# A change to a kernel

A Trainium2 kernel in Tile. Each change is traced through the code before it is run; then its result is given, and at the end why.

## The inputs

From the reference program:

~~~python
kernel_name = 'mk_prb_d2_jaxref_r4_18b752'
~~~

The reference program's inputs, by name, type and shape:

~~~text
L0_attn_x: float32 [8, 512, 256]
L0_attn_W_DKV: float32 [256, 64]
L0_attn_W_UK: float32 [64, 256]
L0_attn_W_UV: float32 [64, 256]
L0_attn_W_UQ: float32 [256, 256]
L0_attn_W_O: float32 [256, 256]
L0_ffn_w1_w: float32 [1024, 256]
L0_ffn_w1_s: float32 [1024]
L0_ffn_w2_w: float32 [1024, 256]
L0_ffn_w2_s: float32 [1024]
L0_ffn_h1_w: float32 [1024, 1024]
L0_ffn_h1_s: float32 [1024]
L0_ffn_h2_w: float32 [1024, 1024]
L0_ffn_h2_s: float32 [1024]
L0_ffn_w3_w: float32 [256, 1024]
L0_ffn_w3_s: float32 [256]
L1_attn_Wqkv: float32 [768, 256]
L1_attn_Wout: float32 [256, 256]
L1_attn_Wpos: float32 [16, 4]
L1_attn_coeffs: float32 [4, 101]
L1_ffn_controller: float32 [256, 16, 4]
L1_ffn_f1: float32 [256, 16, 4, 64]
L1_ffn_f2: float32 [16, 4, 64, 256]
L1_ffn_bias: float32 [16, 4, 64]
~~~

## The kernel

This version passes the check below. Parts that the changes do not touch are left out, as marked.

~~~python
from collections import deque
from contextlib import ExitStack
import numpy as np
import concourse.bass as bass
import concourse.tile as tile
from concourse import mybir
from concourse._compat import with_exitstack
from concourse.masks import make_identity
F32 = mybir.dt.float32
F32R = mybir.dt.float32r
I32 = mybir.dt.int32
BF16 = mybir.dt.bfloat16
AF = mybir.ActivationFunctionType
ALU = mybir.AluOpType
AX = mybir.AxisListType
PSUM = bass.MemoryType.PSUM
DRAM = bass.MemoryType.DRAM
P = 128
B, S, D = 8, 512, 256
NT = B * S // P
TPB = S // P
H, HD = 16, 16
LAT = 64
HID = 1024
NO = HID // P
NTAP, NFILT, RES = 101, 4, 128
ES, ESZ, NE = 64, 64, 16
SKEW = 896
BIG = 1e30
EPS = 1e-5
# ... lines 31 to 33 left out
C_CAUSAL = 26
C_ALL = 538
def shape_constants():
# ... lines 37 to 45 left out
    at = idx[None, :] - np.arange(NTAP)[:, None]
    ramp = np.zeros((NTAP, 2 * S), np.float32)
# ... lines 48 to 50 left out
def block_kernel(ctx: ExitStack, tc: tile.TileContext, a: dict, out: bass.AP):
    nc = tc.nc
    cpool = ctx.enter_context(tc.tile_pool(name="const", bufs=1))
    dram = ctx.enter_context(tc.tile_pool(name="dram", bufs=1, space=DRAM))
    turn = [0]
    def evacuate(dst, src):
        turn[0] ^= 1
        if turn[0]:
# ... lines 59 to 64 stand in the diff
        nc.sync.dma_start(to[b], tokens(src, b))
    def leave_x(b, dst):
        nc.sync.dma_start(tokens(dst, b), x[b])
    def tokens(src, b):
        if src.shape[1] == D:
            return src[b * S : (b + 1) * S, :].rearrange("(t p) d -> p t d", p=P)
        return src[b * P : (b + 1) * P, :].rearrange("p (t d) -> p t d", d=D)
    x1d = dram.tile([B * P, TPB * D], F32, name="x1d")
    x2d = dram.tile([B * P, TPB * D], F32, name="x2d")
# ... lines 74 to 76 left out
    xt1d = dram.tile([B * P, 2 * S], F32, name="xt1d")
    cst = cpool.tile([P, C_CAUSAL], F32, name="cst")
    nc.scalar.dma_start(cst, a["cst"][:, :C_CAUSAL])
    ident = cpool.tile([P, P], F32, name="ident")
    make_identity(nc, ident)
    def load_k(pool, name, width, eng, k=D):
        t = pool.tile([P, k // P, width], F32, name=name)
        eng.dma_start(t, a[name].rearrange("(k p) n -> p k n", p=P))
        return t
# ... lines 86 to 116 stand in the diff
        for _ in transpose_steps(srcs, dst, psum, tag, evacuate):
            pass
    def transpose_steps(srcs, dst, psum, tag, evacuate):
        for i in range(0, len(srcs), 2):
# ... lines 121 to 127 stand in the diff
                ps.rearrange("p d j q -> p d (j q)"),
            )
            yield
    ROW_M = 96
    def split(pool, ps, scale, dst, reverse, bufs):
# ... lines 133 to 143 stand in the diff
    qd1, kd1 = in_dram("qd1"), in_dram("kd1")
    ready1 = set()
    ORDERED = {
        mybir.EngineType.PE,
        mybir.EngineType.DVE,
        mybir.EngineType.Activation,
# ... lines 150 to 169 stand in the diff
            self.prp = pool("prep", 2)
            self.cnp = pool("cn", cn_bufs)
            self.stacks = []
            for i in range(stacks):
                qs = self.fixed.tile([P, 4, S], F32R, name=f"qs{i}")
                ks = self.fixed.tile([P, 4, S], F32R, name=f"ks{i}")
                self.stacks.append((qs, ks))
            self.vst = []
            for i in range(2):
                self.vst.append(self.fixed.tile([P, 4, TPB, 4, 2 * HD], F32, name=f"vst{i}"))
            self.qd, self.kd = qd, kd
# ... lines 181 to 187 stand in the diff
            self.prompt = deque()
            self.tasks = deque()
# ... lines 190 to 201 stand in the diff
                v_ps.rearrange("p j (g r e) -> p j g r e", g=4, e=HD),
            )
        def load(self, t):
            if t >= len(self.order):
                return
            b, g = self.order[t]
            assert (b, g // 2) in self.ready
            if 0 < t < len(self.stacks):
                self.clear(t)
            qs, ks = self.stacks[t % len(self.stacks)]
            rows = slice(g % 2 * 8 * HD, (g % 2 + 1) * 8 * HD)
            q = self.qd[b, g // 2][rows, :].rearrange("(r p) t -> p r t", p=2 * HD)
            k = self.kd[b, g // 2][rows, :].rearrange("(r p) t -> p r t", p=2 * HD)
            for i in range(2):
                nc.sync.dma_start(qs[32 * i : 32 * i + 32].bitcast(F32), q)
            nc.sync.dma_start(ks[0:32].bitcast(F32), k)
            nc.sync.dma_start(ks[32:48].bitcast(F32), k[16:32])
            nc.sync.dma_start(ks[48:64].bitcast(F32), k[0:16])
            least = self.work.tile([P, TPB, 4], F32, tag="least", name="least", bufs=3)
            self.jobs[t] = {"qs": qs, "ks": ks, "v": self.vst[b % len(self.vst)][:, g], "least": least, "p": {}}
        def first(self, s, r):
            t, c = divmod(s, 4)
            job = self.jobs[t]
# ... lines 225 to 231 stand in the diff
                start=True,
                stop=True,
            )
            if self.causal:
                add = self.mask[:, 384 - c * P :]
# ... lines 237 to 265 stand in the diff
            base = min(lo, 256)
            if r == 0:
                job["p"][j] = self.pts.tile([P, 4, S], F32, tag="pt", name="pt")
            pt = job["p"][j]
            pair = base == 256
# ... lines 271 to 302 stand in the diff
                    compare_op=ALU.is_ge,
                    fill=0.0,
# ... lines 305 to 313 stand in the diff
            lo = j * P if self.causal else 0
# ... lines 315 to 321 stand in the diff
                    start=(j == 0),
                    stop=(j == 3),
# ... lines 324 to 348 stand in the diff
                ALU.mult,
            )
# ... lines 351 to 376 stand in the diff
                            start=(d == 0),
# ... lines 378 to 446 stand in the diff
            done()
        yield
    def prep1(b, xn, pools, psum, tag, wqkv, bufs, evacuate):
        for t in range(TPB):
            normalise(1, b, t, xn[:, t, :], xn)
            if t % 2:
# ... lines 453 to 466 stand in the diff
                yield from project(
                    pools[1],
                    psum,
                    tag,
                    [(wqkv[:, k, cols], xt[:, k, :]) for k in range(2)],
                    scale,
                    dst[b, m],
                    (lambda: ready1.add((b, m))) if kind else None,
                    not kind,
                    bufs,
                )
    vbias = dram.tile([H, 2 * S], F32, name="vbias")
    with ExitStack() as layer0:
        wpool = layer0.enter_context(tc.tile_pool(name="ffw", bufs=1))
# ... lines 481 to 496 stand in the diff
                for r in range(0, k // P, rows):
# ... lines 498 to 588 stand in the diff
                    att.keep_v(b, t, v_ps)
                    yield
            def looks_once():
                next(looks, None)
                yield
            def extra0(t):
                if t < 0:
                    fetch_x(xpool, 0, a["x"])
                    fetch_x(xpool, 1, a["x"])
# ... lines 598 to 609 stand in the diff
                    att.prompt.append(looks_once())
            att = Attention(
# ... lines 612 to 618 stand in the diff
                None,
                wo,
# ... lines 621 to 624 left out
            with tc.manual_schedule(engines=ORDERED):
                att.run(extra0)
                assert next(looks, None) is None
        def feed_forward(fast):
            WT = F32R if fast else F32
            with ExitStack() as st:
# ... lines 631 to 634 left out
                ps_f = st.enter_context(tc.tile_pool(name="ps_f", bufs=6, space=PSUM))
                ps_o = st.enter_context(tc.tile_pool(name="ps_o", bufs=2, space=PSUM))
# ... lines 637 to 672 left out
                for b in range(B):
# ... lines 674 to 708 left out
                    for t in range(TPB):
                        rows = slice(t * P, (t + 1) * P)
                        ps = ps_o.tile([P, D], F32, tag="o", name="ffo")
# ... lines 712 to 717 left out
                assert next(ahead, None) is None
        differ = nc.values_load(flag[0:1, 0:1], min_val=0, max_val=4095)
# ... lines 720 to 723 left out
    with ExitStack() as st:
        att1 = Attention(
# ... lines 726 to 732 stand in the diff
            lambda g, r, c: bias[4 * g + r][:, c * P : c * P + S],
            None,
            lambda b: fetch_x(xpool, b, x2d),
# ... lines 736 to 738 left out
        lpool = st.enter_context(tc.tile_pool(name="l1", bufs=1))
        xpool = st.enter_context(tc.tile_pool(name="x1", bufs=1))
        bpool = st.enter_context(tc.tile_pool(name="bias", bufs=1))
        wqkv = load_k(lpool, "wqkvT", 3 * D, nc.scalar)
        wout = load_k(lpool, "woutT", D, nc.scalar)
        att1.w_out = wout
        bias = {}
        def load_bias(heads):
            for h in heads:
                bias[h] = bpool.tile([P, SKEW], F32, name=f"bias{h}")
                row = vbias[h : h + 1, 0:1]
                nc.sync.dma_start(bias[h], bass.AP(row.tensor, row.offset, [[1, P], [1, SKEW]]))
                yield
# ... lines 752 to 771 stand in the diff
                            start=(k == 0),
# ... lines 773 to 779 stand in the diff
            if t < 0:
                att1.ready = ready1
                return
            if t == 0:
                for _ in load_bias(range(4)):
                    pass
# ... lines 786 to 799 stand in the diff
    NP = ES // 2
    with ExitStack() as st:
        pool = lambda name, bufs, **k: st.enter_context(tc.tile_pool(name=name, bufs=bufs, **k))
# ... lines 803 to 805 left out
        ps_a = pool("ps_a", 3, space=PSUM)
        ps_b = pool("ps_b", 3, space=PSUM)
        ps_c = pool("ps_c", 2, space=PSUM)
        def fetch_xn(b):
            t = work.tile([P, TPB, D], F32, tag="xn", name="xn1")
# ... lines 811 to 813 left out
            t = work.tile([P, 2, S], F32, tag="xt", name="xt")
# ... lines 815 to 890 left out
                hi = work.tile([P, D], F32R, tag="hi", name="hi", bufs=2)
                nc.scalar.copy(hi, xn[:, t, :])
                lo = work.tile([P, D], F32R, tag="lo", name="lo", bufs=2)
# ... lines 894 to 934 left out
        NR, NH = 4, 16
# ... lines 936 to 1016 left out
    cst, ramp = shape_constants()
# ... lines 1018 to 1046 left out
    arrays, args = {}, {}
# ... lines 1048 to 1050 left out
        args[name] = nc.dram_tensor(f"in_{name}", v.shape, mybir.dt.from_np(v.dtype), kind="ExternalInput").ap()
# ... lines 1052 to 1056 left out
~~~

## The check

Each version is built for the chip and then run in the instruction-level simulator with its race detector on. The run must end, and the outputs must be finite and agree with the reference within bounds. A version can fail by a data race, a semaphore race, a deadlock, NaN or inf, wrong values, a read of memory that it has not written, or a refusal by the build. The simulator fills memory that was never written with NaN and refuses most reads of bytes that still belong to an earlier tile. Tile gives a tile its slot at its first write; tiles of one tag take their slots in the order in which the code first writes them, while other ready work may be reordered; a deadlock over slots is found when the kernel is built.

## Change 1, to the kernel above

~~~diff
--- before.py
+++ after.py
@@ -59,6 +59,49 @@
             nc.vector.tensor_copy(dst, src)
         else:
             nc.scalar.copy(dst, src)
+    clock = {"PE": 0.0, "DVE": 0.0, "ACT": 0.0, "POOL": 0.0}
+    touched = set()
+    HANDOVER = 0.3
+    def columns_of(ap):
+        n = 1
+        for d in ap.shape[1:]:
+            n *= d
+        return n
+    def takes(engine, op, out, k):
+        if engine == "PE":
+            if op == "transpose":
+                return 0.15
+            n = columns_of(k["rhs"]) * (1 if k["rhs"].dtype == F32R else 4)
+            return 0.013 + n / 2400 * (0.25 if k["lhsT"].shape[-1] == 2 * HD else 1)
+        n = columns_of(out)
+        if engine == "DVE":
+            return 0.08 + n / 960
+        if engine == "ACT":
+            return 0.45 if op == "dma_start" else 0.12 + n / 1220
+        return 0.1 if op == "dma_start" else 0.2 + n / (470 if op == "tensor_tensor" else 4700 / 4)
+    def queue(engine, cost, after=0.0):
+        clock[engine] = max(clock[engine], after) + cost
+        touched.add(engine)
+        return clock[engine]
+    class Timed:
+        def __init__(self, engine, name):
+            self.engine, self.name, self.after = engine, name, 0.0
+        def __getattr__(self, op):
+            f = getattr(self.engine, op)
+            def issue(*args, **k):
+                out = k.get("out", args[0] if args else None)
+                if op == "tensor_tensor_reduce":
+                    out = args[1]
+                queue(self.name, takes(self.name, op, out, k), self.after)
+                self.after = 0.0
+                return f(*args, **k)
+            return issue
+    T_, V_, A_, G_ = (Timed(e, n) for e, n in ((nc.tensor, "PE"), (nc.vector, "DVE"), (nc.scalar, "ACT"), (nc.gpsimd, "POOL")))
+    def evacuate_soon(dst, src):
+        if clock["DVE"] < clock["ACT"]:
+            V_.tensor_copy(dst, src)
+        else:
+            A_.copy(dst, src)
     x = {}
     def fetch_x(pool, b, src, tag="x", to=x):
         to[b] = pool.tile([P, TPB, D], F32, tag=tag, name="x")
@@ -86,31 +129,31 @@
     mv = cpool.tile([P, 2, NT, 2], F32, name="mv")
     rstd = cpool.tile([P, 2, NT], F32, name="rstd")
     power = cpool.tile([P, TPB], F32, name="power")
-    nc.gpsimd.memset(power, -0.5)
+    G_.memset(power, -0.5)
     def norm_stats(layer, b, pool):
         for _ in norm_steps(layer, b, pool):
             pass
     def norm_steps(layer, b, pool):
         for t in range(TPB):
             st = pool.tile([P, 6], F32, tag="bn", name="bn")
-            nc.vector.bn_stats(st, x[b][:, t, :])
-            nc.vector.bn_aggr(mv[:, layer, b * TPB + t, :], st)
+            V_.bn_stats(st, x[b][:, t, :])
+            V_.bn_aggr(mv[:, layer, b * TPB + t, :], st)
             if t % 2:
                 yield
         ve = pool.tile([P, TPB], F32, tag="ve", name="ve")
-        nc.vector.tensor_scalar_add(ve, mv[:, layer, b * TPB : (b + 1) * TPB, 1], EPS)
+        V_.tensor_scalar_add(ve, mv[:, layer, b * TPB : (b + 1) * TPB, 1], EPS)
         yield
         r0 = pool.tile([P, TPB], F32, tag="r0", name="r0")
-        nc.gpsimd.tensor_tensor(r0, ve, power, ALU.pow)
+        G_.tensor_tensor(r0, ve, power, ALU.pow)
         yield
         r2 = pool.tile([P, TPB], F32, tag="r2", name="r2")
-        nc.vector.tensor_mul(r2, r0, r0)
-        nc.vector.tensor_mul(r2, r2, ve)
-        nc.vector.tensor_scalar(r2, r2, -0.5, 1.5, ALU.mult, ALU.add)
-        nc.vector.tensor_mul(rstd[:, layer, b * TPB : (b + 1) * TPB], r0, r2)
+        V_.tensor_mul(r2, r0, r0)
+        V_.tensor_mul(r2, r2, ve)
+        V_.tensor_scalar(r2, r2, -0.5, 1.5, ALU.mult, ALU.add)
+        V_.tensor_mul(rstd[:, layer, b * TPB : (b + 1) * TPB], r0, r2)
     def normalise(layer, b, t, dst, src=None):
         i = b * TPB + t
-        nc.vector.tensor_scalar(
+        V_.tensor_scalar(
             dst, (x[b] if src is None else src)[:, t, :], mv[:, layer, i, 0:1], rstd[:, layer, i : i + 1], ALU.subtract, ALU.mult
         )
     def transpose_tiles(srcs, dst, psum, tag):
@@ -121,7 +164,7 @@
             ps = psum.tile([P, 2, 2, P], F32, tag=tag, name="xT_ps")
             for j in range(2):
                 for d in range(2):
-                    nc.tensor.transpose(ps[:, d, j, :], srcs[i + j][:, d * P : (d + 1) * P], ident)
+                    T_.transpose(ps[:, d, j, :], srcs[i + j][:, d * P : (d + 1) * P], ident)
             yield
             evacuate(
                 dst[:, :, i * P : (i + 2) * P],
@@ -133,11 +176,11 @@
         rows = dst.rearrange("(h l i) t -> l h i t", l=2, i=HD)
         way = slice(None, None, -1) if reverse else slice(None)
         hi = pool.tile([P, S], F32R, tag="hi", name="hi", bufs=bufs)
-        nc.scalar.activation(hi[:, way], ps, AF.Copy, scale=scale)
+        A_.activation(hi[:, way], ps, AF.Copy, scale=scale)
         nc.sync.dma_start(rows[0], hi.bitcast(F32))
         yield
         lo = pool.tile([P, S], F32R, tag="lo", name="lo", bufs=bufs)
-        nc.vector.scalar_tensor_tensor(lo[:, way], ps, scale, hi[:, way].bitcast(F32), ALU.mult, ALU.subtract)
+        V_.scalar_tensor_tensor(lo[:, way], ps, scale, hi[:, way].bitcast(F32), ALU.mult, ALU.subtract)
         nc.sync.dma_start(rows[1], lo.bitcast(F32))
     def in_dram(name):
         return {(b, m): dram.tile([2 * P, S], F32, name=f"{name}_{b}_{m}") for b in range(B) for m in range(2)}
@@ -150,20 +193,18 @@
         mybir.EngineType.Pool,
         mybir.EngineType.SP,
     }
-    def pause():
-        for _ in range(2):
-            yield
     class Attention:
-        def __init__(self, st, causal, order, lag, stacks, qd, kd, bias_of, w_out, fetch, done, cn_bufs):
-            self.when = (0, 0) if causal else (1, 1)
-            self.late = (1, 3) if causal else (2, 0)
-            self.causal, self.order, self.lag, self.bias_of = causal, order, lag, bias_of
+        def __init__(self, st, causal, order, stacks, qd, kd, bias_of, w_out, fetch, done, cn_bufs):
+            self.load_from = 0 if causal else 5
+            self.lead, self.feed = 40, 1.0
+            self.causal, self.order, self.bias_of = causal, order, bias_of
             self.w_out, self.fetch, self.done = w_out, fetch, done
             pool = lambda name, bufs, **k: st.enter_context(tc.tile_pool(name=name, bufs=bufs, **k))
             self.ps_s = pool("ps_s", 3, space=PSUM)
             self.ps_t = pool("ps_t", 2, space=PSUM)
             self.ps_c = pool("ps_c", 1, space=PSUM)
-            self.ps_m = pool("ps_m", 2, space=PSUM)
+            self.ps_m = pool("ps_m", 1, space=PSUM)
+            self.ps_k = pool("ps_k", 1, space=PSUM)
             self.fixed = pool("stacks", 1)
             self.work = pool("aw", 2)
             self.pts = pool("pts", 3)
@@ -181,7 +222,7 @@
             self.jobs = {}
             if causal:
                 self.mask = self.fixed.tile([P, S], F32, name="mask")
-                nc.scalar.dma_start(self.mask, a["cst"][:, C_CAUSAL:])
+                A_.dma_start(self.mask, a["cst"][:, C_CAUSAL:])
             self.cn, self.cnT = {}, {}
             self.ready = set()
             self.taken = set()
@@ -190,12 +231,12 @@
             self.spare = deque()
         def clear(self, i):
             qs, ks = self.stacks[i]
-            nc.gpsimd.memset(qs[64:, :, :].bitcast(F32), 0.0)
-            nc.gpsimd.memset(ks[64:, :, :].bitcast(F32), 0.0)
-            nc.gpsimd.memset(ks[ROW_M : ROW_M + 2, :, :].bitcast(F32), -1.0)
+            G_.memset(qs[64:, :, :].bitcast(F32), 0.0)
+            G_.memset(ks[64:, :, :].bitcast(F32), 0.0)
+            G_.memset(ks[ROW_M : ROW_M + 2, :, :].bitcast(F32), -1.0)
             if i < len(self.vst):
-                nc.gpsimd.memset(self.vst[i], 1.0)
-        def keep_v(self, b, t, v_ps, copy=nc.vector.tensor_copy):
+                G_.memset(self.vst[i], 1.0)
+        def keep_v(self, b, t, v_ps, copy=V_.tensor_copy):
             assert b < len(self.vst) or (b - len(self.vst), 3) in self.taken
             copy(
                 self.vst[b % len(self.vst)][:, :, t : t + 2, :, :HD].rearrange("p g j r e -> p j g r e"),
@@ -225,7 +266,7 @@
             width = (c + 1) * P if self.causal else S
             n = max(width, 256)
             ps = self.ps_s.tile([P, S], F32, tag="s", name="s_ps")
-            nc.tensor.matmul(
+            T_.matmul(
                 ps[:, :n],
                 lhsT=job["qs"][:ROW_M, r, c * P : (c + 1) * P],
                 rhs=job["ks"][:ROW_M, r, :n],
@@ -237,29 +278,32 @@
             else:
                 add = self.bias_of(self.order[t][1], r, c)
             junk = self.work.tile([P, S], F32, tag="junk", name="junk")
-            nc.vector.tensor_tensor_reduce(
+            V_.tensor_tensor_reduce(
                 junk[:, :width], ps[:, :width], add, 1.0, 3e38, ALU.add, ALU.min, job["least"][:, c, r : r + 1]
             )
         def maxima(self, t):
             job = self.jobs[t]
             parts = self.work.tile([P, 2, 4, TPB], F32R, tag="parts", name="parts")
             by_tile = parts.rearrange("p l r c -> l p c r")
-            nc.vector.tensor_copy(by_tile[0], job["least"])
-            nc.vector.tensor_tensor(by_tile[1], job["least"], by_tile[0].bitcast(F32), ALU.subtract)
-            yield
-            yield from pause()
+            V_.tensor_copy(by_tile[0], job["least"])
+            V_.tensor_tensor(by_tile[1], job["least"], by_tile[0].bitcast(F32), ALU.subtract)
+            yield
             n = 4 * TPB
             ps = self.ps_m.tile([2 * n, P], F32, tag="m", name="m_ps")
-            nc.tensor.transpose(ps, parts.rearrange("p l r c -> p (l r c)").bitcast(F32), ident)
+            T_.transpose(ps, parts.rearrange("p l r c -> p (l r c)").bitcast(F32), ident)
             yield True
             rows = self.work.tile([2 * n, P], F32R, tag="rows", name="rows")
-            nc.scalar.copy(rows, ps)
+            A_.copy(rows, ps)
             for part in range(2):
                 (nc.scalar if self.causal else nc.sync).dma_start(
                     job["qs"][ROW_M + part : ROW_M + part + 1].bitcast(F32), rows[part * n : (part + 1) * n, :].bitcast(F32)
                 )
-            yield
-        def second(self, n, r):
+            self.rows_at[t] = clock["ACT"] + 3.5
+            yield
+        def bank_at(self, v):
+            pair = self.causal and v // 4 % 4 >= 2
+            return 0.0 if pair and v % 2 else self.bank_t[0]
+        def second(self, n, r, at, exps, done_at):
             t, j = divmod(n, 4)
             job = self.jobs[t]
             lo = j * P if self.causal else 0
@@ -271,32 +315,46 @@
             if not pair or r % 2 == 0:
                 job["t"] = self.ps_t.tile([P, S], F32, tag="t", name="t_ps")
             ps = job["t"]
-            at = 256 * (1 - r % 2) if pair else 0
-            nc.tensor.matmul(
-                ps[:, base - at : S - at],
+            off = 256 * (1 - r % 2) if pair else 0
+            T_.matmul(
+                ps[:, base - off : S - off],
                 lhsT=job["ks"][:, r, j * P : (j + 1) * P],
                 rhs=job["qs"][:, r, base:],
                 start=True,
                 stop=True,
             )
+            A_.after = V_.after = at
             if not self.causal:
                 bias = self.bias_of(self.order[t][1], r, j)
                 if r == 0 or (r == 1 and n % 2):
-                    nc.vector.tensor_tensor(pt[:, r, :], ps, bias, ALU.add)
+                    V_.tensor_tensor(pt[:, r, :], ps, bias, ALU.add)
+                    free = added = clock["DVE"]
                 else:
-                    nc.scalar.copy(pt[:, r, :], ps)
-                    nc.gpsimd.tensor_tensor(pt[:, r, :], pt[:, r, :], bias, ALU.add)
+                    A_.copy(pt[:, r, :], ps)
+                    free = clock["ACT"]
+                    G_.after = free + HANDOVER
+                    G_.tensor_tensor(pt[:, r, :], pt[:, r, :], bias, ALU.add)
+                    added = clock["POOL"]
+                if r % 2:
+                    exps.append((max(added, job["added"]) + HANDOVER, n, r // 2))
+                job["added"] = added
             elif not pair:
-                nc.scalar.activation(pt[:, r, lo:], ps[:, lo:], AF.Exp, scale=-1.0)
+                A_.activation(pt[:, r, lo:], ps[:, lo:], AF.Exp, scale=-1.0)
+                free = clock["ACT"]
             elif r % 2:
-                nc.scalar.activation(
+                A_.activation(
                     pt[:, r - 1 : r + 1, lo:],
                     ps.rearrange("p (r q) -> p r q", r=2)[:, :, lo - 256 :],
                     AF.Exp,
                     scale=-1.0,
                 )
+                free = clock["ACT"]
+            A_.after = V_.after = 0.0
+            if not pair or r % 2:
+                self.bank_t = [self.bank_t[1], free + HANDOVER / 2]
             if self.causal and r == 3:
-                nc.gpsimd.affine_select(
+                G_.after = clock["ACT"] + HANDOVER
+                G_.affine_select(
                     out=pt[:, :, lo : lo + P],
                     in_=pt[:, :, lo : lo + P],
                     pattern=[[0, 4], [1, P]],
@@ -305,9 +363,12 @@
                     base=0,
                     channel_multiplier=-1,
                 )
-        def exp(self, n, half):
+                done_at[n] = clock["POOL"] + HANDOVER
+        def exp(self, n, half, done_at):
             pt = self.jobs[n // 4]["p"][n % 4][:, 2 * half : 2 * half + 2, :]
-            nc.scalar.activation(pt, pt, AF.Exp, scale=-1.0)
+            A_.activation(pt, pt, AF.Exp, scale=-1.0)
+            if half:
+                done_at[n] = clock["ACT"] + HANDOVER
         def weigh(self, n):
             t, j = divmod(n, 4)
             job = self.jobs[t]
@@ -315,7 +376,7 @@
             if j == 0:
                 job["ctx"] = self.ps_c.tile([P, S], F32, tag="c", name="ctx_ps")
             for r in range(4):
-                nc.tensor.matmul(
+                T_.matmul(
                     job["ctx"][32 * r : 32 * r + 32, lo:],
                     lhsT=job["v"][:, j, r, :],
                     rhs=job["p"][j][:, r, lo:],
@@ -324,25 +385,26 @@
                 )
         def take(self, t):
             self.taken.add(self.order[t])
+            self.cx_free = False
             cx = self.work.tile([P, S], F32, tag="cx", name="cx", bufs=1)
-            nc.scalar.copy(cx, self.jobs.pop(t)["ctx"])
+            A_.copy(cx, self.jobs.pop(t)["ctx"])
             return self.finish(t, cx)
         def finish(self, t, cx):
             b, g = self.order[t]
             if g == 3 and self.fetch is not None:
                 self.fetch(b)
-            yield from pause()
             tp = self.ps_m.tile([P, TPB, P], F32, tag="m", name="tp_ps")
             for c in range(TPB):
-                nc.tensor.transpose(tp[:, c, :], cx[:, c * P : (c + 1) * P], ident)
+                T_.transpose(tp[:, c, :], cx[:, c * P : (c + 1) * P], ident)
+            self.cx_free = True
             yield True
             by_head = tp.rearrange("p c (r e) -> p c r e", e=2 * HD)
             inv = self.work.tile([P, TPB, 4], F32, tag="inv", name="inv")
-            nc.vector.reciprocal(inv, by_head[:, :, :, HD])
+            V_.reciprocal(inv, by_head[:, :, :, HD])
             d, half = divmod(g, 2)
             if half == 0:
                 self.cn[b] = self.cnp.tile([P, TPB, P], F32, tag="cn", name="cn")
-            nc.vector.tensor_tensor(
+            V_.tensor_tensor(
                 self.cn[b][:, :, half * 4 * HD : (half + 1) * 4 * HD].rearrange("p c (r e) -> p c r e", e=HD),
                 by_head[:, :, :, :HD],
                 inv.unsqueeze(3).to_broadcast([P, TPB, 4, HD]),
@@ -351,26 +413,24 @@
             yield
             if half == 0:
                 return
-            yield from pause()
             cn = self.cn.pop(b)
             if d == 0:
                 self.cnT[b] = self.work.tile([P, 2, S], F32, tag="cnT", name="cnT", bufs=1)
             cnT = self.cnT[b]
             ps = self.ps_m.tile([P, S], F32, tag="m", name="ct_ps")
             for c in range(TPB):
-                nc.tensor.transpose(ps[:, c * P : (c + 1) * P], cn[:, c, :], ident)
+                T_.transpose(ps[:, c * P : (c + 1) * P], cn[:, c, :], ident)
             yield True
-            nc.scalar.copy(cnT[:, d, :] if self.causal else cnT[:, d, ::-1], ps)
+            A_.copy(cnT[:, d, :] if self.causal else cnT[:, d, ::-1], ps)
             yield
             if d == 0:
                 return
             self.cnT.pop(b)
-            yield from pause()
             for c in range(0, TPB, 2):
                 ps = self.ps_m.tile([P, 2, D], F32, tag="m", name="o_ps")
                 for i in range(2):
                     for d in range(2):
-                        nc.tensor.matmul(
+                        T_.matmul(
                             ps[:, i, :],
                             lhsT=cnT[:, d, (c + i) * P : (c + i + 1) * P],
                             rhs=self.w_out[:, d, :],
@@ -378,69 +438,135 @@
                             stop=(d == 1),
                         )
                     yield True
-                nc.vector.tensor_add(x[b][:, c : c + 2, :], x[b][:, c : c + 2, :], ps)
+                V_.tensor_add(x[b][:, c : c + 2, :], x[b][:, c : c + 2, :], ps)
                 yield
             self.done(b)
         def run(self, extra):
             jobs = len(self.order)
-            behind, urgent, held = deque(), deque(), [None]
-            def advance(queue, n=1):
-                for _ in range(n):
-                    while queue:
-                        try:
-                            next(queue[0])
-                            break
-                        except StopIteration:
-                            queue.popleft()
-            def close():
-                while held[0] or urgent or behind:
-                    queue = held[0] or urgent or behind
+            units = 16 * jobs
+            for e in clock:
+                clock[e] = 0.0
+            self.cx_free = True
+            self.rows_at, self.stack_at, self.bank_t = {}, {}, [0.0, 0.0]
+            bank_s = [0.0] * 3
+            closing, urgent = deque(), deque()
+            ready_at = {"tasks": 0.0, "close": 0.0}
+            held = [None]
+            done_at, exps = {}, deque()
+            def piece(queue, kind):
+                while queue:
+                    touched.clear()
                     try:
-                        held[0] = queue if next(queue[0]) else None
-                        return
+                        said = next(queue[0])
                     except StopIteration:
                         queue.popleft()
-                        held[0] = None
+                        if queue is held[0]:
+                            held[0] = None
+                        continue
+                    if kind == "close":
+                        held[0] = queue if said else None
+                    ready_at[kind] = max([clock[e] for e in touched], default=0.0) + HANDOVER
+                    return True
+                return False
             extra(-1)
-            advance(self.tasks, 6)
+            piece(self.tasks, "tasks")
             self.clear(0)
-            while self.tasks:
-                advance(self.tasks)
+            while piece(self.tasks, "tasks"):
+                pass
+            for e in clock:
+                clock[e] = 0.0
+            ready_at["tasks"] = 0.0
             self.load(0)
-            after, slot = self.late
-            for n in range(-self.lag, 4 * jobs + after):
-                s = n + self.lag
-                if s < 4 * jobs and s % 4 == 0:
-                    extra(s // 4)
-                for r in range(4):
-                    if s < 4 * jobs:
-                        self.first(s, r)
-                    if 0 <= n < 4 * jobs:
-                        self.second(n, r)
-                    if not self.causal and r % 2 == 0 and 0 <= n - 1 < 4 * jobs:
-                        self.exp(n - 1, r // 2)
-                    if r == slot and 0 <= n - after < 4 * jobs:
-                        self.weigh(n - after)
-                        if (n - after) % 4 == 3:
-                            behind.append(self.take((n - after) // 4))
-                    close()
-                    if s < 4 * jobs and (s % 4, r) == self.when:
-                        if s // 4 % 4 == 3:
-                            while self.tasks:
-                                advance(self.tasks)
-                        self.load(s // 4 + 1)
-                    advance(self.prompt)
-                    advance(self.tasks or self.spare)
-                if s < 4 * jobs and s % 4 == 3:
-                    urgent.append(self.maxima(s // 4))
-            while behind or urgent:
-                close()
-            while self.spare:
-                advance(self.spare)
+            self.stack_at[0] = 0.0
+            loaded, u, v, w = 1, 0, 0, 0
+            while w < 4 * jobs or closing or urgent or self.tasks or self.spare:
+                now = clock["PE"]
+                if loaded < jobs and u >= 16 * (loaded - 1) + self.load_from and v >= 16 * (loaded - 3) and not (urgent and not self.causal):
+                    b, g = self.order[loaded]
+                    if (b, g // 2) not in self.ready:
+                        if u >= 16 * loaded - 4 and self.tasks:
+                            piece(self.tasks, "tasks")
+                            continue
+                    else:
+                        self.load(loaded)
+                        self.stack_at[loaded] = now + 6.0
+                        loaded += 1
+                while exps and exps[0][0] <= now + HANDOVER:
+                    self.exp(*exps.popleft()[1:], done_at)
+                s_at = t_at = w_at = c_at = k_at = 1e9
+                if u < units and u // 16 < loaded and u - v < self.lead:
+                    s_at = max(bank_s[u % 3], self.stack_at[u // 16])
+                if v < u and v // 16 in self.rows_at and (v % 4 or v // 4 < w + 3):
+                    t_at = max(self.rows_at[v // 16], self.bank_at(v))
+                if w < 4 * jobs and w in done_at and (self.cx_free or w % 4 < 3):
+                    w_at = done_at[w]
+                closer = held[0] or urgent or closing
+                if closer:
+                    c_at = ready_at["close"]
+                worker = self.tasks or self.spare
+                if worker:
+                    k_at = ready_at["tasks"]
+                soon = now + 0.05
+                ahead = clock["DVE"] - now
+                if s_at <= soon and ahead < self.feed:
+                    do = "s"
+                elif t_at <= soon and max(clock["ACT"], clock["POOL"] - 1.0) - now < self.feed:
+                    do = "t"
+                elif c_at <= soon and urgent:
+                    do = "c"
+                elif w_at <= soon:
+                    do = "w"
+                elif c_at <= soon:
+                    do = "c"
+                elif k_at <= soon:
+                    do = "k"
+                elif s_at <= soon:
+                    do = "s"
+                elif t_at <= soon:
+                    do = "t"
+                else:
+                    nearest = min(s_at, t_at, w_at, c_at, k_at, exps[0][0] if exps else 1e9)
+                    assert nearest < 1e9, (u, v, w, loaded)
+                    clock["PE"] = max(nearest, now + 0.01)
+                    continue
+                if do == "s":
+                    if u % 16 == 0:
+                        extra(u // 16)
+                    T_.after = s_at
+                    V_.after = max(now, s_at) + 0.23 + HANDOVER
+                    self.first(u // 4, u % 4)
+                    bank_s[u % 3] = clock["DVE"] + HANDOVER / 2
+                    u += 1
+                    if u % 16 == 0:
+                        urgent.append(self.maxima(u // 16 - 1))
+                        ready_at["close"] = max(ready_at["close"], clock["DVE"])
+                    touched.clear()
+                    if self.prompt:
+                        try:
+                            next(self.prompt[0])
+                        except StopIteration:
+                            self.prompt.popleft()
+                elif do == "t":
+                    T_.after = t_at
+                    self.second(v // 4, v % 4, max(now, t_at) + 0.23 + HANDOVER, exps, done_at)
+                    v += 1
+                elif do == "w":
+                    T_.after = w_at
+                    self.weigh(w)
+                    if w % 4 == 3:
+                        A_.after = clock["PE"] + HANDOVER
+                        if not closing and not held[0]:
+                            ready_at["close"] = clock["PE"] + 2 * HANDOVER + 0.5
+                        closing.append(self.take(w // 4))
+                    w += 1
+                elif do == "c":
+                    piece(closer, "close")
+                else:
+                    piece(worker, "tasks")
     def project(pool, psum, tag, pairs, scale, dst, done=None, reverse=False, bufs=4):
         ps = psum.tile([P, S], F32, tag=tag, name="proj_ps")
         for i, (l, r) in enumerate(pairs):
-            nc.tensor.matmul(ps, lhsT=l, rhs=r, start=(i == 0), stop=(i == len(pairs) - 1))
+            T_.matmul(ps, lhsT=l, rhs=r, start=(i == 0), stop=(i == len(pairs) - 1))
             yield
         yield from split(pool, ps, scale, dst, reverse, bufs)
         if done is not None:
@@ -453,14 +579,12 @@
                 yield
         nc.sync.dma_start(tokens(xn1d, b), xn)
         yield
-        yield from pause()
         xt = pools[0].tile([P, 2, S], F32, tag="xT", name="xT")
         for i in range(0, TPB, 2):
             yield from transpose_steps(
                 [xn[:, i + j, :] for j in range(2)], xt[:, :, i * P : (i + 2) * P], psum, tag, evacuate
             )
         yield xt
-        yield from pause()
         for m in range(2):
             for kind, dst, scale in ((0, qd1, -(HD**-0.5)), (1, kd1, 1.0)):
                 cols = slice(kind * D + m * P, kind * D + (m + 1) * P)
@@ -481,16 +605,16 @@
         scales = {}
         for name in ("s1", "s2", "sh1", "sh2"):
             scales[name] = wpool.tile([P, NO], F32, name=name)
-            nc.gpsimd.dma_start(scales[name], a[name])
+            G_.dma_start(scales[name], a[name])
         s3 = wpool.tile([P, D], F32, name="s3")
-        nc.gpsimd.dma_start(s3, a["s3"].partition_broadcast(P))
+        G_.dma_start(s3, a["s3"].partition_broadcast(P))
         ffw = (("w1T", D, HID), ("w2T", D, HID), ("h1T", HID, HID), ("h2T", HID, HID), ("w3T", HID, D))
         copied = {n: dram.tile([k, w], F32, name=f"{n}_c") for n, k, w in ffw}
         somed = dram.tile([P, 1], I32, name="somed")
         flag = wpool.tile([1, 1], I32, name="flag")
         def look_at_weights(pool):
             bits = pool.tile([P, HID], I32, name="bits")
-            nc.vector.memset(bits, 0)
+            V_.memset(bits, 0)
             behind = None
             for n, k, w in ffw:
                 rows = HID // w
@@ -498,91 +622,89 @@
                     st = pool.tile([P, rows, w], F32, tag="st", name="st", bufs=2)
                     at = slice(r * P, (r + rows) * P)
                     if behind is not None:
-                        nc.vector.tensor_tensor(bits, bits, behind, ALU.bitwise_or)
+                        V_.tensor_tensor(bits, bits, behind, ALU.bitwise_or)
                     nc.sync.dma_start(st, a[n][at, :].rearrange("(k p) n -> p k n", p=P))
                     nc.sync.dma_start(copied[n][at, :], a[n][at, :])
                     behind = st.rearrange("p k n -> p (k n)").bitcast(I32)
                     yield
-            nc.vector.tensor_tensor(bits, bits, behind, ALU.bitwise_or)
+            V_.tensor_tensor(bits, bits, behind, ALU.bitwise_or)
             some = pool.tile([P, 1], I32, name="some")
-            nc.vector.tensor_single_scalar(bits, bits, 4095, ALU.bitwise_and)
-            nc.vector.tensor_reduce(some, bits, AX.X, ALU.max)
+            V_.tensor_single_scalar(bits, bits, 4095, ALU.bitwise_and)
+            V_.tensor_reduce(some, bits, AX.X, ALU.max)
             nc.sync.dma_start(somed, some)
             row = pool.tile([1, P], I32, name="row")
             nc.sync.dma_start(row, somed.rearrange("p o -> o p"))
             yield
-            nc.vector.tensor_reduce(flag, row, AX.X, ALU.max)
+            V_.tensor_reduce(flag, row, AX.X, ALU.max)
             yield
         with ExitStack() as st:
             qkvw = st.enter_context(tc.tile_pool(name="qkvw", bufs=1))
             wdkv = load_k(qkvw, "wdkv", LAT, nc.scalar)
             wuq = load_k(qkvw, "wuq", D, nc.scalar)
             wuk = qkvw.tile([LAT, D], F32, name="wuk")
-            nc.scalar.dma_start(wuk, a["wuk"])
+            A_.dma_start(wuk, a["wuk"])
             wuv = qkvw.tile([LAT, D], F32, name="wuv")
-            nc.scalar.dma_start(wuv, a["wuv"])
+            A_.dma_start(wuv, a["wuv"])
             wo = load_k(qkvw, "wo", D, nc.scalar)
             xpool = st.enter_context(tc.tile_pool(name="x0", bufs=4))
             sp = st.enter_context(tc.tile_pool(name="setup", bufs=1))
             looks = look_at_weights(sp)
             coef = sp.tile([NFILT, NTAP], F32, name="coef")
-            nc.gpsimd.dma_start(coef, a["coeffs"])
+            G_.dma_start(coef, a["coeffs"])
             wpos = sp.tile([NFILT, H], F32, name="wpos")
-            nc.gpsimd.dma_start(wpos, a["wposT"])
+            G_.dma_start(wpos, a["wposT"])
             def bias_by_distance():
-                t_ps = att.ps_m.tile([NTAP, H], F32, tag="m", name="t_ps")
-                nc.tensor.matmul(t_ps, lhsT=coef, rhs=wpos, start=True, stop=True)
+                t_ps = att.ps_k.tile([NTAP, H], F32, tag="k", name="t_ps")
+                T_.matmul(t_ps, lhsT=coef, rhs=wpos, start=True, stop=True)
                 yield
                 taps = sp.tile([NTAP, H], F32, name="taps")
-                nc.vector.tensor_scalar_mul(taps, t_ps, -1.0)
+                V_.tensor_scalar_mul(taps, t_ps, -1.0)
                 yield
                 for i in range(2):
                     half = slice(i * S, (i + 1) * S)
                     ramp = sp.tile([NTAP, S], F32, tag="ramp", name="ramp")
-                    nc.gpsimd.dma_start(ramp, a["ramp"][:, half])
-                    vb_ps = att.ps_m.tile([H, S], F32, tag="m", name="vb_ps")
-                    nc.tensor.matmul(vb_ps, lhsT=taps, rhs=ramp, start=True, stop=True)
+                    G_.dma_start(ramp, a["ramp"][:, half])
+                    vb_ps = att.ps_k.tile([H, S], F32, tag="k", name="vb_ps")
+                    T_.matmul(vb_ps, lhsT=taps, rhs=ramp, start=True, stop=True)
                     yield
                     vb = sp.tile([H, S], F32, tag="vb", name="vb")
-                    evacuate(vb, vb_ps)
-                    nc.gpsimd.dma_start(vbias[:, half], vb)
+                    evacuate_soon(vb, vb_ps)
+                    G_.dma_start(vbias[:, half], vb)
                     yield
             ckvs = {}
             def prep0(b):
-                pool, psum = att.prp, att.ps_m
+                pool, psum = att.prp, att.ps_k
                 yield from norm_steps(0, b, pool)
                 xn = [pool.tile([P, D], F32, tag="xn", name="xn", bufs=4) for _ in range(TPB)]
                 for t in range(TPB):
                     normalise(0, b, t, xn[t])
                     if t % 2:
                         yield
-                yield from pause()
                 xnT = pool.tile([P, 2, S], F32, tag="xnT", name="xnT")
                 for i in range(0, TPB, 2):
-                    yield from transpose_steps(xn[i : i + 2], xnT[:, :, i * P : (i + 2) * P], psum, "m", evacuate)
+                    yield from transpose_steps(xn[i : i + 2], xnT[:, :, i * P : (i + 2) * P], psum, "k", evacuate_soon)
                 nc.sync.dma_start(xnd[b * P : (b + 1) * P, :], xnT.rearrange("p k n -> p (k n)"))
-                yield from pause()
-                c_ps = psum.tile([LAT, S], F32, tag="m", name="c_ps")
+                c_ps = psum.tile([LAT, S], F32, tag="k", name="c_ps")
                 for k in range(2):
-                    nc.tensor.matmul(c_ps, lhsT=wdkv[:, k, :], rhs=xnT[:, k, :], start=(k == 0), stop=(k == 1))
+                    T_.matmul(c_ps, lhsT=wdkv[:, k, :], rhs=xnT[:, k, :], start=(k == 0), stop=(k == 1))
                 ckv = ckvs[b] = pool.tile([LAT, S], F32, tag="ckv", name="ckv")
                 yield
-                evacuate(ckv, c_ps)
+                evacuate_soon(ckv, c_ps)
                 yield
                 for m in range(2):
                     cols = slice(m * P, (m + 1) * P)
                     yield from project(
-                        pool, psum, "m", [(wuq[:, k, cols], xnT[:, k, :]) for k in range(2)], -(HD**-0.5), att.qd[b, m]
+                        pool, psum, "k", [(wuq[:, k, cols], xnT[:, k, :]) for k in range(2)], -(HD**-0.5), att.qd[b, m]
                     )
                     yield from project(
-                        pool, psum, "m", [(wuk[:, cols], ckv)], 1.0, att.kd[b, m], lambda: att.ready.add((b, m))
+                        pool, psum, "k", [(wuk[:, cols], ckv)], 1.0, att.kd[b, m], lambda: att.ready.add((b, m))
                     )
             def values0(b):
-                psum, ckv = att.ps_m, ckvs.pop(b)
+                psum, ckv = att.ps_k, ckvs.pop(b)
                 for t in range(0, TPB, 2):
-                    v_ps = psum.tile([P, 2, D], F32, tag="m", name="v_ps")
+                    v_ps = psum.tile([P, 2, D], F32, tag="k", name="v_ps")
                     for j in range(2):
-                        nc.tensor.matmul(
+                        T_.matmul(
                             v_ps[:, j, :], lhsT=ckv[:, (t + j) * P : (t + j + 1) * P], rhs=wuv, start=True, stop=True
                         )
                         yield
@@ -598,12 +720,14 @@
                     att.tasks.append(prep0(0))
                     att.tasks.append(values0(0))
                     return
-                if t % 4 == 0 and t // 4 + 1 < B:
-                    att.tasks.append(prep0(t // 4 + 1))
-                if t % 4 == 2 and t // 4 + 1 < B:
+                if t == 0:
+                    att.tasks.append(prep0(1))
+                if t % 4 == 1 and t // 4 + 2 < B:
+                    fetch_x(xpool, t // 4 + 2, a["x"])
+                if t % 4 == 3 and t // 4 + 1 < B:
                     att.tasks.append(values0(t // 4 + 1))
                 if t % 4 == 3 and t // 4 + 2 < B:
-                    fetch_x(xpool, t // 4 + 2, a["x"])
+                    att.tasks.append(prep0(t // 4 + 2))
                 if t == 3:
                     att.spare.append(bias_by_distance())
                 if t % 4:
@@ -612,7 +736,6 @@
                 st,
                 True,
                 [(b, g) for b in range(B) for g in range(4)],
-                7,
                 4,
                 in_dram("qd0"),
                 in_dram("kd0"),
@@ -726,7 +849,6 @@
             st,
             False,
             [(b, g) for b in range(B) for g in range(4)],
-            6,
             4,
             qd1,
             kd1,
@@ -752,20 +874,20 @@
         xts = {}
         xtp = st.enter_context(tc.tile_pool(name="xt1", bufs=1))
         def prep_here(b):
-            for step in prep1(b, x_in.pop(b), (xtp, att1.prp), att1.ps_m, "m", wqkv, 2, nc.scalar.copy):
+            for step in prep1(b, x_in.pop(b), (xtp, att1.prp), att1.ps_k, "k", wqkv, 2, A_.copy):
                 if step is not None:
                     xts[b] = step
-                    nc.scalar.dma_start(xt1d[b * P : (b + 1) * P, :], step.rearrange("p k n -> p (k n)"))
+                    A_.dma_start(xt1d[b * P : (b + 1) * P, :], step.rearrange("p k n -> p (k n)"))
                     if b + 1 < B:
                         fetch_x(xpool, b + 1, x2d, "in", x_in)
                 yield
         def values1(b):
-            psum, xt = att1.ps_m, xts.pop(b)
+            psum, xt = att1.ps_k, xts.pop(b)
             for t in range(0, TPB, 2):
-                v_ps = psum.tile([P, 2, D], F32, tag="m", name="v_ps")
+                v_ps = psum.tile([P, 2, D], F32, tag="k", name="v_ps")
                 for j in range(2):
                     for k in range(2):
-                        nc.tensor.matmul(
+                        T_.matmul(
                             v_ps[:, j, :],
                             lhsT=xt[:, k, (t + j) * P : (t + j + 1) * P],
                             rhs=wqkv[:, k, 2 * D : 3 * D],
@@ -773,7 +895,7 @@
                             stop=(k == 1),
                         )
                     yield
-                att1.keep_v(b, t, v_ps, nc.scalar.copy)
+                att1.keep_v(b, t, v_ps, A_.copy)
                 yield
         x_in = {}
         def extra1(t):
@@ -786,14 +908,15 @@
                 xts[0] = xtp.tile([P, 2, S], F32, tag="xT", name="xT")
                 nc.sync.dma_start(xts[0].rearrange("p k n -> p (k n)"), xt1d[:P, :])
                 fetch_x(xpool, 1, x2d, "in", x_in)
-                att1.tasks.append(iter([None] * 10))
                 att1.tasks.append(values1(0))
             if t < 3:
                 att1.prompt.append(load_bias(range(4 * t + 4, 4 * t + 8)))
-            if t % 4 == 0 and t // 4 + 1 < B:
-                att1.tasks.append(prep_here(t // 4 + 1))
-            if t % 4 == 2 and t // 4 + 1 < B:
+            if t == 0:
+                att1.tasks.append(prep_here(1))
+            if t % 4 == 3 and t // 4 + 1 < B:
                 att1.tasks.append(values1(t // 4 + 1))
+            if t % 4 == 3 and t // 4 + 2 < B:
+                att1.tasks.append(prep_here(t // 4 + 2))
         with tc.manual_schedule(engines=ORDERED):
             att1.run(extra1)
     NG = 64
~~~

### Trace

1. Hunks in order.
 - Adds `clock`, `takes`, `queue`, `Timed`, the wrappers `T_ V_ A_ G_`, and `evacuate_soon`. Apart from `evacuate_soon`, which picks DVE or ACT by `clock`, these are Python bookkeeping around the same engine calls.
 - Norm, transpose and `split` calls go through the wrappers.
 - `pause` goes. `Attention` loses `lag`. PSUM `ps_m` goes from 2 to 1 and `ps_k` (1) is new.
 - `maxima`, `second`, `exp` record estimated times; `take` and `finish` set `cx_free`. `rows_at`, `done_at`, `bank_t`, `cx_free` are new.
 - `run` becomes a greedy scheduler over u (first), v (second), w (weigh), closers and tasks.
 - `prep0`, `values0`, `bias_by_distance`, `prep_here`, `values1` move to `ps_k`, tag "k".
 - `extra0` and `extra1` move fetch, prep and values to other jobs. The drain of tasks at every fourth job is gone.

2. Wrappers. `__getattr__` fires only for missing names, so `engine`, `name`, `after` are safe. `issue` returns `f(*args, **k)` unchanged. The matmul calls shown pass `lhsT` and `rhs` by keyword, as `takes` needs. `affine_select` passes `out=`. `tensor_tensor_reduce` uses args[1], which is `ps`. `copy=V_.tensor_copy` is evaluated after `V_` exists. The wrappers leave operands, engines and memories unchanged: Pool's compute still gets only SBUF (among others `pt`, `ve`, `power`, the stacks), which meets the Trainium skill's PSUM page, where GpSimd cannot access PSUM.

3. PSUM count. 3 + 2 + 1 + 1 + 1 = 8 banks; before it was 3 + 2 + 1 + 2 = 8. No SBUF tile grows. It fits.

4. One slot of `ps_m`: can a second closer open a tile before the first is read? `yield True` follows each transpose or matmul group, and `held[0] = queue if said else None` keeps `closer = held[0] or ...` on that queue. In `maxima`, `rows` is copied in the next piece. In `finish`, `tp`, `ct_ps` and `o_ps` are each read before a plain `yield`. A new `urgent.append` does not alter `held[0]`. Closed.

5. Score and bank order. `ps_s` has 3 slots; `first` emits matmul and reduction together, so no cycle forms. `ps_t` in pair mode keeps a bank over two r values, and both are read at r odd, before a third tile is opened.

6. Tag "pt", 3 slots. Tile n is first written at v = 4n or, in pair mode, at the v after it, and v = 4n is allowed only if `v // 4 < w + 3`, so w >= n-2 and `weigh(n-3)` is emitted. In layer 1 `weigh` needs `w in done_at`, set by `exp` with half 1, and `exps` is FIFO, so both halves precede it. Closed.

7. Stacks, 4 of them. `load(t)` needs `v >= 16 * (loaded - 3)`. For loaded = 4, v >= 16, so all of job 0's `second` reads are emitted. A middle trip, loaded = 17: v >= 224, so jobs 0 to 13 are read; the stack's earlier user is job 13. The last, 31: v >= 448, jobs to 27. Exact each time.

8. Shift rows. `second` reads rows up to ROW_M+1 of `qs`; `v // 16 in self.rows_at` holds only after `maxima` has emitted the two DMAs. "least" has 3 slots: at u = 16t, v >= 16t-39, inside or past job t-3, so `maxima(t-3)` is emitted. Closed.

9. `vst`, two buffers. Does `keep_v` for batch b meet its assertion? `values0(b)` is appended at t = 4b-1, u = 64b-16. The lead rule `u - v < 40` gives v >= 64b-55, so v = 64b-56 was issued, with v//4 = 16b-14. That needed w >= 16b-16, so job 4(b-2)+3 is taken. For b = 2: u = 112, v >= 73, w >= 16, job 3 taken. The lead of 40 fits exactly. Layer 1 uses the same numbers.

10. The other direction: can `weigh` read `vst` before `keep_v` has written the batch? `run` has no test for it; `w_at` looks only at `done_at` and `cx_free`. `weigh(16)` needs v >= 68 and must come before v = 76. `values0(1)` enters the queue at u = 48, behind what remains of `prep0(1)`. That prep is forced if its first half is missing at u = 60 and its second at u = 92, but the six pieces of values are not forced. If late, `vst[1]` holds the 1.0 of `clear(1)`, and the values would be wrong but finite.

11. Testing step 10 by model times, layer 0. Per job PE: `first` 2.5, `second` 2.5, `weigh` 2.3, closers about 2, total about 9.3 us. DVE without tasks is near 8 and ACT near 7.5. The t banks cost about 1.2 us per use over two banks, near 7 us per job, and ACT's other work plus the blocks of `weigh` (0.9 us at j = 0) stretch this to about 9. Tasks are last in priority but are taken whenever the bank, feed or lead gates close. During start-up v waits for `rows_at`, with its + 3.5, while s is held by DVE at 0.41 us, so many of the 26 pieces of prep run. Then v = 0 to 68 takes about 40 us for the rest. The order looks attainable but no line guarantees it. This stays open as a risk.

12. Layer 1 for the same risk. `values1(0)` is six pieces queued at u = 0; v cannot start until 16 reductions of 0.61 us and the rows, about 13 us. DVE costs over 13 us per job against about 12.7 us of PE without tasks, so gaps exist. Comfortable.

13. One slot of `ps_k`: `worker = self.tasks or self.spare`. If `bias_by_distance` has opened `t_ps` or `vb_ps` and `extra0` then adds tasks, the next "k" tile's matmul waits for a reader emitted later. With `values0` that is a cycle: `keep_v` on DVE waits for PE, PE waits for `tensor_scalar_mul` later on DVE. It needs t = 7, 11, ... to fall inside the short six-piece spare. Between those jobs 32 task pieces run first. Possible, not shown to happen.

14. Other tags. "cx" has 1 slot; the fourth `weigh` waits for `cx_free`, set after the transposes reading the old `cx`. x0 has 4 slots: x[4] is fetched at t = 9, u = 144, w >= 24, so take(5) is done. It needed finish(4)'s transposes, hence all of finish(3), the last user of x[0]. "xT" has 1 slot in layer 1: `values1(b)` stands before `prep_here(b+1)` in the queue. `ckvs` entries are made by `prep0(b)` before `values0(b)`. Closed.

15. Progress. Not-ready loads run tasks from u = 16*loaded-4, and `prep0(b+2)` is queued well before. `nearest` includes `exps[0][0]`. `looks_once` is called 24 times for 2+2+8+8+2+2 = 24 yields. Both `run` loops end with w = 128 and empty queues.

16. Weighing. No certain fault appears. The possible ones are `weigh` before `keep_v` (wrong values) and the spare interrupted on `ps_k` (deadlock), both dependent on the clock model. The riskiest new access is `weigh`'s read of `vst`; the queue order with `(v % 4 or v // 4 < w + 3)` and the lead closes the overwrite side, and the timing only makes the other side likely. The forecast is a pass with clear reservation.

Verdict before the run: it passes the check (chance of passing: 64 in 100).

### Result

The version passed the check.

## Why change 1 passed

A near version deadlocked:

~~~text
DeadlockException: Deadlock detected!
Tile cx_1239 (needed by I-1240, InstTensorCopy from kernel.py::97) is waiting for a slot of tag 'cx' (without tag= or offset=, a tile's tag is its name) of pool 'aw' (bufs=1); all of that tag's slots are held by cx_1079.
Tile t_ps_1269 (needed by I-1270, InstMatmult from kernel.py::97) is waiting for a slot of tag 't' of pool 'ps_t' (bufs=2); all of that tag's slots are held by t_ps_1241, t_ps_1244.
If the tiles on a line above must be live at the same time, raise bufs= for their tag or give some of them another tag.
  line 1169, in kernel: with tile.TileContext(nc) as tc:
~~~

From that version to this one (the hunks that bear on the fault; 2 others are left out):

~~~diff
--- before.py
+++ after.py
@@ -386,4 +386,5 @@
         def take(self, t):
             self.taken.add(self.order[t])
+            self.cx_free = False
             cx = self.work.tile([P, S], F32, tag="cx", name="cx", bufs=1)
             A_.copy(cx, self.jobs.pop(t)["ctx"])
@@ -396,4 +397,5 @@
             for c in range(TPB):
                 T_.transpose(tp[:, c, :], cx[:, c * P : (c + 1) * P], ident)
+            self.cx_free = True
             yield True
             by_head = tp.rearrange("p c (r e) -> p c r e", e=2 * HD)
@@ -445,4 +447,5 @@
             for e in clock:
                 clock[e] = 0.0
+            self.cx_free = True
             self.rows_at, self.stack_at, self.bank_t = {}, {}, [0.0, 0.0]
             bank_s = [0.0] * 3
@@ -496,5 +499,5 @@
                 if v < u and v // 16 in self.rows_at and (v % 4 or v // 4 < w + 3):
                     t_at = max(self.rows_at[v // 16], self.bank_at(v))
-                if w < 4 * jobs and w in done_at:
+                if w < 4 * jobs and w in done_at and (self.cx_free or w % 4 < 3):
                     w_at = done_at[w]
                 closer = held[0] or urgent or closing
~~~

The easiest break is the single `cx` slot. `take` puts a copy into a new `cx` on ACT, and that copy must wait for the four transposes in `finish` that read the old one. The rule comes from the message and the code: with bufs=1, the old tile's last readers must be emitted on PE before any PE instruction that depends on work queued behind the new copy. `manual_schedule(engines=ORDERED)` keeps each engine in emission order.

The near version tested only `w in done_at`. Its message shows `cx_1239`, for I-1240, waiting on `cx_1079`, and `t_ps_1269`, for matmul I-1270, waiting on `t_ps_1241` and `t_ps_1244`. The likely cycle: the copy heads ACT; readers of the two t banks stand behind it; PE stops at I-1270; the transposes that would free `cx_1079` were emitted later on PE.

Here `take` sets `self.cx_free = False`, `finish` sets it True just after emitting the transposes, and `(self.cx_free or w % 4 < 3)` holds back the fourth `weigh` of a job, after which `run` calls `take`. The old copy's readers therefore always precede the next copy. The kernel before the change also had bufs=1; its `close()` after every r slot moved the closers on steadily. The hunks that move prep and values were not run apart.

On a chip. No chip run of this version is shown, and a pass in the simulator leaves that open.

The trace in hindsight. The forecast was right. Step 14 decided it: `cx_free`, set after the transposes, guards the one `cx` slot, though the step did not draw the ACT and `ps_t` cycle and step 16 ranked `vst` higher. One false step: step 8 says "`second` reads rows up to ROW_M+1 of `qs`", but `rhs=job["qs"][:, r, base:]` reads all 128 rows; rows 98 to 127 are the zeros of `clear`. Steps 11 and 12 rest on clock estimates, and step 13 left its case open. The pass settles that, in the order this deterministic schedule emits, `keep_v` was not late enough to fail the check and the `ps_k` spare met no deadlock. No printed line forbids either under other timings.

To carry over. When a fixed emission cadence becomes a greedy one over in-order engines, check for each one-slot tag that the old tile's last reader is emitted before the new tile's first write. Follow what would queue behind that write if it is not.
